# Graph network: typed attention, degree-normalised, gated and mean aggregation layers

A Trainium2 kernel in raw Bass, and a series of changes to it. Each change is traced through the code, then its result is given.

The kernel runs four graph layers over node tables kept in SBUF, taking edges in tiles of 128 and in quads of four tiles. For each quad the DVE builds a one-hot `S` by comparing `iota` with `REL`; the PE, except in layer 0's scores pass, aggregates with it into `PSA`, and `row_adder` adds those sums to the accumulator rows of the destination blocks. Layer 0 and the gated pass also turn the one-hot on the PE into `STP`, which lies in `PB[0]` and `PB[3]`, and the ACT copies it to `ST`. Four node projections transpose blocks into `PB[0]` and `PB[1]` and multiply into `PB[2]` and `PB[3]`. Counting semaphores per pass and per projection order the engines, and the DVE's `Chain` waits for the completion of each instruction passed through `c(...)`.

## The inputs

The reference program's inputs, by name, type and shape:

~~~text
x: float32 [6250, 128]
src: int32 [106250]
dst: int32 [106250]
edge_attr_128: float32 [106250, 128]
node_type_3: int32 [6250]
L0_gnn_global_context: float32 [64]
L0_gnn_Wk: float32 [3, 128, 128]
L0_gnn_Wq: float32 [3, 128, 128]
L0_gnn_Wv: float32 [3, 128, 128]
L0_gnn_rel_att: float32 [8, 16, 16]
L0_gnn_rel_msg: float32 [8, 16, 16]
L0_gnn_rel_pri: float32 [8]
L0_gnn_Wa: float32 [3, 128, 128]
L0_gnn_skip: float32 [3]
L0_gnn_ln_g: float32 [128]
L0_gnn_ln_b: float32 [128]
L0_gnn_film_w: float32 [64, 256]
L0_gnn_film_b: float32 [256]
L2_gnn_W_root: float32 [128, 128]
L2_gnn_b_root: float32 [128]
L2_gnn_W_msg: float32 [128, 128]
L2_gnn_W_src: float32 [128, 128]
L2_gnn_W_dst: float32 [128, 128]
L2_gnn_W_edge: float32 [128, 128]
L3_gnn_W_l: float32 [128, 128]
L3_gnn_b_l: float32 [128]
L3_gnn_W_r: float32 [128, 128]
L3_gnn_gamma: float32 [128]
L3_gnn_beta: float32 [128]
~~~

## The kernel

This version passes the check below. Parts that the changes do not touch are left out, as marked.

~~~python
import numpy as np
import concourse.bass as bass
from concourse import mybir
from contextlib import ExitStack
F32 = mybir.dt.float32
BF16 = mybir.dt.bfloat16
I32 = mybir.dt.int32
ALU = mybir.AluOpType
ACT = mybir.ActivationFunctionType
AX = mybir.AxisListType
P = 128
D = 128
HEADS = 8
DH = D // HEADS
TYPES = 3
CTX = 64
EPS = 1e-5
ALIGN = 16
QUAD = 4
RING = 4
DEEP = 8
UNROLL = 8
GROUP = 16
NEG = -1e30
PAD_NODE = 1 << 20
# ... lines 26 to 43 left out
def wait(eng, sem, value):
    if isinstance(value, int) and value <= 0:
        return
    eng.wait_ge(sem, value)
def build(nc, sz, a):
    NB, NS, T = sz.blocks, sz.slots, sz.tiles
    NQ, PARTS = sz.quads, sz.parts
    ctx = ExitStack()
    with ctx:
        def sb(name, shape, dt=F32):
            return ctx.enter_context(nc.sbuf_tensor(name, shape, dt))
        def sem(name):
            return ctx.enter_context(nc.semaphore(name))
        def dram(name, shape, dt=F32):
            return nc.dram_tensor(name, shape, dt, kind="Internal").ap()
# ... lines 59 to 63 left out
        X = sb("X", [P, NS, D])
        H = sb("H", [P, NS, D])
        QTR = sb("QTR", [P, NS * D])
        accw = NS * (D + HEADS + 1)
        fw = sz.span + 2
        ACCR = sb("ACCR", [P, max(NS * 2 * D, accw + 3 * sz.span)])
        FLG = sb("FLG", [P, max(PARTS * fw // 2, 2 * QUAD * 2 * D + T, 3 * T)])
        MV = sb("MV", [P, RING, QUAD, D])
        G = sb("G", [P, RING * QUAD * 2 * D])
        SCR = sb("SCR", [P, 3072])
        S = sb("S", [P, RING, QUAD, P])
        ST = sb("ST", [P, 2, QUAD, P])
        REL = sb("REL", [P, T])
        SRC = sb("SRC", [P, T], I32)
        BROW = sb("BROW", [1, T], I32)
        W = sb("W", [P, TYPES * 3 * D])
        ROWS = sb("ROWS", [P, 5, D])
        ident = sb("ident", [P, P])
        identb = sb("identb", [P, P], BF16)
        iota = sb("iota", [P, P])
        MASK = sb("MASK", [P, NS, TYPES])
        ALPHA = sb("ALPHA", [P, NS])
        DEG = sb("DEG", [P, NS])
        OUTDEG = sb("OUTDEG", [P, NS])
# ... lines 88 to 90 left out
        LASTK = sb("LASTK", [1, 8], I32)
        QT = QTR[:, 0:NS * D].rearrange("p (b d) -> p b d", d=D)
        acc0 = ACCR[:, 0:accw].rearrange("p (b d) -> p b d", d=D + HEADS + 1)
        acc1 = ACCR[:, 0:NS * D].rearrange("p (b d) -> p b d", d=D)
        acc2 = ACCR[:, 0:NS * 2 * D].rearrange("p (b d) -> p b d", d=2 * D)
        STATS = ACCR[:, 0:NS * 6].rearrange("p (b k) -> p b k", k=6)
        AT = ACCR[:, accw:accw + 2 * sz.span].rearrange("p (r g e) -> p r g e", r=2, e=P)
        FMAX = ACCR[:, accw + 2 * sz.span:accw + 3 * sz.span]
        flags = FLG[:, 0:PARTS * fw // 2].bitcast(BF16).rearrange("p (m j) -> p m j", m=PARTS)
        SROW = FLG[0:1, 2 * QUAD * 2 * D:2 * QUAD * 2 * D + T].bitcast(I32)
        RHS = FLG[:, 0:2 * QUAD * 2 * D].rearrange("p (r j d) -> p r j d", r=2, j=QUAD)
        G2 = G[:, :].rearrange("p (r j d) -> p r j d", r=RING, j=QUAD)
        G1 = G[:, :].rearrange("p (r j d) -> p r j d", r=DEEP, j=QUAD)
        PSA = ctx.enter_context(nc.psum_tensor("PSA", [P, 2, QUAD, 2 * D], F32))
        PB = [ctx.enter_context(nc.psum_tensor(f"PB{i}", [P, 512], F32)) for i in range(4)]
        STP = [PB[3 * r][:, 0:256].bitcast(BF16).rearrange("p (j e) -> p j e", j=QUAD) for r in range(2)]
        QD = [PB[1 + r][:, :].rearrange("p (j d) -> p j d", j=QUAD) for r in range(2)]
        HOP = PB[3][:, 3 * P:4 * P]
        dve_done = sem("dve_done")
        consts = sem("consts")
        def edge_sems(n):
            s = {"onehot_ready": sem(f"onehot_ready_{n}")}
            if n != "scores":
                s |= {k: sem(f"{k}_{n}") for k in ("agg_done", "rows_added")}
            if n != "messages":
                s["gathered"] = [sem(f"gathered{r}_{n}") for r in range(DEEP if n in ("degree", "mean") else RING)]
            return s
        block = ctx.enter_context(nc.Block())
        reg_note = "computed on the chip from the tile's position, always in range"
        def at(i, u, d, ring=RING):
            v = u + d
            i = i + v // UNROLL if v // UNROLL else i
            v %= UNROLL
            return i * UNROLL + v, v % ring, i * (UNROLL // ring) + v // ring, v
        def valid(q):
            return not isinstance(q, int) or 0 <= q < NQ
        def steps(eng, fn, trailing):
            for u in range(UNROLL):
# ... lines 129 to 137 left out
        LAG = sz.part_iters + 1
# ... lines 139 to 171 left out
        def group_of(i, u, d):
            v = u + d
            i = i + v // UNROLL if v // UNROLL else i
            return i * (UNROLL * QUAD // GROUP) + (v % UNROLL) // QUAD
        def CLINE(k):
            return W[0:1, TYPES * D + k * P:TYPES * D + (k + 1) * P]
        def has_block(b):
            return not isinstance(b, int) or 0 <= b < NS
        class Chain:
            def __init__(self, eng, s):
                self.eng, self.sem, self.n = eng, s, 0
            def __call__(self, ins):
                ins.then_inc(self.sem, 1)
                self.n += 1
                self.eng.wait_ge(self.sem, self.n)
        def bc(ap, shape, dim):
            return ap.unsqueeze(dim).to_broadcast(shape)
        c_ready = sem("consts_ready")
        dst_loaded = sem("dst_loaded")
# ... lines 191 to 231 left out
        NE = NB + 1
        flag_dmas = HEADS * (PARTS + 1) + 1
        NC = sz.cols
        WK = 3 * D
        TC = -(-sz.edges // P)
        DSTI = G[:, 0:TC].bitcast(I32)
        DSTF = G[:, T:T + TC]
        DSTK = G[:, T:2 * T]
        SRCW = G[:, 2 * T:3 * T].bitcast(I32).rearrange("p (c e) -> p c e", c=NC)
        DSTW = G[:, 3 * T:3 * T + NC * (P + 1)].bitcast(I32).rearrange("p (c e) -> p c e", c=NC)
        SRCF = SCR[:, 0:T].rearrange("p (c e) -> p c e", c=NC)
        RELF = SCR[:, T:2 * T].rearrange("p (c e) -> p c e", c=NC)
        JUNK = SCR[:, 2 * T:2 * T + TC]
        JUNKA = G[:, 2 * T:2 * T + TC]
        VAL = SCR[:, 2 * T:3 * T].rearrange("p (c e) -> p c e", c=NC)
        STARTS = SCR[:, 2 * T:2 * T + T // 2].bitcast(BF16).rearrange("p (c e) -> p c e", c=NC)
        DKF = DSTK.rearrange("p (c e) -> p c e", c=NC)
        KEYW = G[:, 0:T].rearrange("p (c e) -> p c e", c=NC)
        q0 = [0]
        def cut(n, dt=F32):
            v = QTR[:, q0[0]:q0[0] + n]
            q0[0] += n
            return v if dt == F32 else v.bitcast(dt)
        ON_ACT = NS * 3 // 5
        half = NE // 2
# ... lines 257 to 267 left out
        M = cut(NC * NE).rearrange("p (c b) -> p c b", c=NC)
        MD = cut(NC * NE).rearrange("p (c b) -> p c b", c=NC)
        thrI = cut(NE, I32)
        iotaI = cut(P, I32)
        NTI = cut(NS, I32)
        SKIP = cut(4)
        SIG = cut(4)
        PRI8 = cut(HEADS)
        SF = S[:, :, :, :].rearrange("p r j e -> p (r j e)")
        WKT = SF[:, 0:384].rearrange("p (t d) -> p t d", t=3)
        WVT = SF[:, 384:768].rearrange("p (t d) -> p t d", t=3)
        ATTB, MSGB = SF[:, 768:896], SF[:, 896:1024]
        FILMW = SF[0:CTX, 1024:1280]
        CTXB = SF[0:CTX, 1280:1408]
        CTXC = SF[0:CTX, 1408:1409]
        W3 = W[:, :].rearrange("p (t c) -> p t c", t=TYPES)
        WA = W[:, 0:TYPES * D].rearrange("p (t c) -> p t c", t=TYPES)
        PRI = ROWS[:, 0, :]
        MB = G[:, 0:2 * WK].rearrange("p (r t d) -> p r t d", r=2, t=3)
        HT = G[:, 2 * WK:4 * WK].rearrange("p (r t d) -> p r t d", r=2, t=3)
        STG = G[:, 4 * WK:4 * WK + 4 * D].rearrange("p (r d) -> p r d", r=2)
        def proj_sems(n):
            s = {k: sem(f"{k}_{n}") for k in ("placed", "turned", "copied", "multiplied", "evacuated", "inputs")}
            if n in ("typed_qkv", "gate_nodes"):
                s["stored"] = [sem(f"stored{r}_{n}") for r in range(2)]
            return s
        proj = [proj_sems(n) for n in ("typed_qkv", "typed_out", "gate_nodes", "sage")]
        proj_w = [
# ... lines 296 to 300 left out
        def pe_proj(pe, n):
            s, (ni, w, cols) = proj[n], proj_w[n]
            pe.wait_ge(s["inputs"], 1)
            def step(b, r):
                if has_block(b):
                    pe.wait_ge(s["placed"], b + 1)
                    wait(pe, s["copied"], b - 1)
                    for t in range(ni):
                        last = nc.tensor.transpose(PB[r][:, t * P:(t + 1) * P], MB[:, r, t, :], ident[:, :])
                    last.then_inc(s["turned"], 1)
                m = b - 1
                if has_block(m):
                    pe.wait_ge(s["copied"], m + 1)
                    wait(pe, s["evacuated"], m - 1)
                    for t in range(ni):
                        last = nc.tensor.matmul(PB[2 + (1 - r)][:, 0:cols], HT[:, 1 - r, t, :], w(t),
                                                start=t == 0, stop=t == ni - 1)
                    last.then_inc(s["multiplied"], 1)
            pairs(pe, step, 1)
        def act_proj(act, n):
            s, (ni, w, cols) = proj[n], proj_w[n]
            def step(b, r):
                act.wait_ge(s["turned"], b + 1)
                wait(act, s["multiplied"], b - 1)
                nc.scalar.copy(HT[:, r, 0:ni, :].rearrange("p t d -> p (t d)"),
                               PB[r][:, 0:ni * P]).then_inc(s["copied"], 1)
            pairs(act, step, 0)
        def dve_proj(dve, n):
            s = proj[n]
            dve.sem_inc(s["inputs"], 1)
            def copy(dst, src):
                return nc.vector.tensor_scalar(dst, src, 1.0, None, ALU.mult)
            def step(b, r):
                if has_block(b):
                    wait(dve, s["turned"], b - 1)
                if n == 3 and has_block(b):
                    copy(MB[:, r, 0:1, :], QT[:, bass.ds(b, 1), :])
                if n in (2, 3) and has_block(b):
                    copy(MB[:, r, n - 2:n - 1, :], H[:, bass.ds(b, 1), :]).then_inc(s["placed"], 1)
                if n in (0, 1) and has_block(b):
                    src = H if n == 0 else acc0
                    nc.vector.tensor_tensor(
                        MB[:, r, :, :], src[:, bass.ds(b, 1), 0:D].to_broadcast([P, 3, D]),
                        MASK[:, bass.ds(b, 1), :].rearrange("p o t -> p (o t)").unsqueeze(2).to_broadcast([P, 3, D]),
                        ALU.mult).then_inc(s["placed"], 1)
                m, rm = b - 2, r
                if has_block(m):
                    dve.wait_ge(s["multiplied"], m + 1)
                    ps = PB[2 + rm]
                    row = lambda tab: tab[:, bass.ds(m, 1), :].rearrange("p o d -> p (o d)")
                    if n == 1:
                        nc.vector.tensor_tensor(row(QT), row(QT), ps[:, 0:D], ALU.add).then_inc(s["evacuated"], 1)
                        return
                    if n == 3:
                        copy(row(QT), ps[:, 0:D]).then_inc(s["evacuated"], 1)
                        return
                    if n == 0:
                        nc.vector.tensor_tensor(row(QT), ps[:, 2 * D:3 * D], PRI, ALU.mult)
                    else:
                        copy(row(QT), ps[:, 2 * D:3 * D])
                        nc.vector.tensor_tensor(row(H), row(H), ps[:, 3 * D:4 * D], ALU.add)
                    half = m // 2 if isinstance(m, int) else None
                    if isinstance(m, int):
                        wait(dve, s["stored"][rm], half * 16)
                    else:
                        dve.wait_ge(s["stored"][rm], (m - rm) * 8)
                    copy(STG[:, rm, :], ps[:, 0:2 * D]).then_inc(s["evacuated"], 1)
            pairs(dve, step, 2)
            dve.wait_ge(s["evacuated"], NS)
        def sp_proj(sp, n):
            s = proj[n]
            def step(b, r):
                sp.wait_ge(s["evacuated"], b + 1)
                sp.dma_start(tab2[bass.ds(b * P, P), :], STG[:, r, :]).then_inc(s["stored"][r], 16)
# ... lines 375 to 387 left out
        PROD = SCR[:, 0:1024].rearrange("p (r j d) -> p r j d", r=2, j=QUAD)
        ABUF = SCR[:, 1024:1280].rearrange("p (r c) -> p r c", r=2)
        WMW = D + HEADS + 1
        WM = SCR[:, 1280:1280 + 2 * QUAD * WMW].rearrange("p (r j d) -> p r j d", r=2, j=QUAD)
        AE = SCR[:, 2400:2656].rearrange("p (r c) -> p r c", r=2)
        ATS = SCR[:, 2656:2912].rearrange("p (r e) -> p r e", r=2)
        LOH = SCR[:, 0:1024].bitcast(BF16).rearrange("p (r j c) -> p r j c", r=RING, j=QUAD)
        HIH = SCR[:, 1024:1024 + RING * QUAD * NS // 2].bitcast(BF16).rearrange("p (r j c) -> p r j c", r=RING, j=QUAD)
        LO = FLG[:, 0:T // 2].bitcast(BF16)
        HI = FLG[:, T // 2:T].bitcast(BF16)
        SRCPM = FLG[:, T:2 * T].bitcast(I32)
        SRCTMP = FLG[:, 2 * T:3 * T].bitcast(I32)
        PRE = SCR[:, 0:1024].rearrange("p (r j d) -> p r j d", r=2, j=QUAD)
        EA = SCR[:, 1024:3072].rearrange("p (r j e) -> p r j e", r=RING, j=QUAD)
        ATP = PB[3][:, 0:P]
        AEP = PB[3][:, P:2 * P]
        HISTP = PB[2][:, 0:NS]
        def registers(eng, row, q, most):
            _, values = nc.values_load_multi_w_load_instructions(
                row[0:1, bass.ds(q * QUAD, QUAD)], engines=[eng.engine], min_val=0, max_val=most,
                skip_runtime_bounds_check_because=reg_note)
            return values
        def pool_gathers(pool, n, rows, table):
            s = ps[n]
# ... lines 412 to 426 left out
        def _(pool):
            nc.gpsimd.memset(ident[:, :], 0.0).then_inc(consts, 1)
            pool.wait_ge(consts, 1)
            nc.gpsimd.affine_select(out=ident[:, :], in_=ident[:, :], compare_op=ALU.not_equal, fill=1.0,
                                    base=0, pattern=[[-1, P]], channel_multiplier=1)
            nc.gpsimd.iota(iotaI, pattern=[[1, P]], base=0, channel_multiplier=0)
            nc.gpsimd.iota(thrI, pattern=[[P, NE]], base=0, channel_multiplier=0)
            nc.gpsimd.iota(pI, pattern=[[0, 1]], base=0, channel_multiplier=1)
            nc.gpsimd.iota(cI, pattern=[[8, NC]], base=0, channel_multiplier=0).then_inc(c_ready, 1)
            pool.wait_ge(windows_known, 1)
            pool.sem_inc(may_gather, 1)
# ... lines 438 to 459 left out
            def each(out, x, y, op):
                nc.gpsimd.tensor_tensor(out, x, y, op).then_inc(pool_added, 1)
                steps_done[0] += 1
                pool.wait_ge(pool_added, steps_done[0])
            each(QT, H[:, :, :], ALPHA[:, :].unsqueeze(2).to_broadcast(node), ALU.mult)
            each(H[:, :, :], H[:, :, :], bc(ROWS[:, 3, :], node, 1), ALU.mult)
            each(X[:, :, :], X[:, :, :], H[:, :, :], ALU.add)
            each(X[:, :, :], X[:, :, :], bc(ROWS[:, 2, :], node, 1), ALU.add)
            pool.wait_ge(table_out, 16)
            pool_gathers(pool, 2, G1, tab1)
            pool.wait_ge(proj[2]["inputs"], 1)
            each(X[:, :, :], X[:, :, :], bc(ROWS[:, 0, :], node, 1), ALU.add)
            nc.gpsimd.memset(acc2, 0.0).then_inc(acc_cleared, 1)
            for r in range(2):
# ... lines 474 to 478 left out
            def step(i, u):
                q, slot, turn, _ = at(i, u, 0)
                wait(sp, gated["pre_done"], q - RING + 1)
                for j, first in enumerate(registers(sp, SROW, q, sz.edge_end)):
                    sp.dma_start(EA[:, slot, j, :], a["ea_t"][:, bass.ds(first, P)]).then_inc(ea_loaded[slot], 16)
# ... lines 484 to 486 left out
            def step(i, u, scores, messages):
                q, slot, turn, _ = at(i - LAG, u, 0)
                if messages and valid(q):
                    sp.wait_ge(mv_stored[slot], (turn + 1) * 16)
                    sp.sem_inc(may_move, 1)
                    wait(sp, weighted["weighted"], q - RING + 1)
                    sp.sem_inc(may_move, 1)
                    sp.dma_start(MV[:, slot, :, :].rearrange("p j d -> p (j d)"),
                                 mvd[bass.ds(q, 1), :, :].rearrange("o p f -> (o p) f")).then_inc(mv_loaded[slot], 16)
                q, slot, turn, _ = at(i, u, 0)
                if scores and valid(q):
                    sp.wait_ge(s["gathered"][slot], (turn + 1) * 64)
                    sp.sem_inc(may_move, 1)
                    sp.dma_start(mvd[bass.ds(q, 1), :, :].rearrange("o p (j d) -> (o p) j d", j=QUAD),
                                 G2[:, slot, :, D:2 * D]).then_inc(mv_stored[slot], 16)
            layer0_steps(sp, step)
        def row_bc(v, n):
            return v.rearrange("(o n) -> o n", o=1).to_broadcast([P, n])
        @block.sync
        def _(sp):
# ... lines 507 to 552 left out
            if left:
                sp.dma_start(a["out"][whole * P:sz.nodes, :], X[0:left, whole, :]).then_inc(out_stored, 16)
            sp.wait_ge(out_stored, 32 if left else 16)
        def bf_view(slot, j):
            return S[:, slot, j, :].bitcast(BF16)[:, 1::2]
        def pe_turn_onehot(pe, s, onehot, q, slot, par, banks):
            pe.wait_ge(onehot, q + 1)
# ... lines 560 to 570 left out
        def pe_plain(pe, n):
            s = ps[n]
            def step(i, u):
                q, slot, turn, v = at(i, u, 0)
                if n == 2:
                    pe.wait_ge(hist_ready, q + 1)
                    for j in range(QUAD):
                        first = isinstance(q, int) and q == 0 and j == 0
                        final = isinstance(q, int) and q == NQ - 1 and j == QUAD - 1
                        nc.tensor.matmul(HISTP, LOH[:, slot, j, :], HIH[:, slot, j, :], start=first, stop=final,
                                         skip_group_check=True)
                _, deep, round_, _ = at(i, u, 0, DEEP)
                pe.wait_ge(s["gathered"][deep], (round_ + 1) * 64)
                pe_agg(pe, n, q, slot, v % 2, lambda j: G1[:, deep, j, :], D)
            steps(pe, step, 0)
        @block.tensor
        def _(pe):
            pe.wait_ge(counted, half + 1)
            pe.wait_ge(counted_too, NE - half)
            nc.tensor.matmul(PB[0][:, 0:NE], ones, cnt, start=True, stop=True).then_inc(totals, 1)
            pe.wait_ge(w_loaded, 16 * 13)
            for t in range(TYPES):
                nc.tensor.matmul(PB[1][:, t * D:(t + 1) * D], WKT[:, t, :], ATTB, start=True, stop=True)
                nc.tensor.matmul(PB[2][:, t * D:(t + 1) * D], WVT[:, t, :], MSGB, start=True, stop=True)
            pe.wait_ge(film_in, 1)
            nc.tensor.matmul(PB[3][:, 0:2 * D], CTXB, FILMW, start=True, stop=True).then_inc(w_combined, 1)
            pe.wait_ge(tiles_masked, 1)
            for c in range(NC):
                for k, f in enumerate((RELF, SRCF)):
                    last = nc.tensor.transpose(PB[2 * k + c // 4][:, (c % 4) * P:(c % 4 + 1) * P], f[:, c, :], ident[:, :])
            last.then_inc(tiles_turned, 1)
            pe_proj(pe, 0)
# ... lines 603 to 606 left out
            def hop(lhs, rhs, dst):
                hops[0] += 1
                pe.wait_ge(hop_in, hops[0])
                nc.tensor.matmul(dst, lhs, rhs, start=True, stop=True).then_inc(hop_out, 1)
# ... lines 611 to 620 left out
            def step(i, u, scores, messages):
# ... lines 622 to 634 left out
                if scores and valid(q) and v % 4 == 3:
# ... lines 636 to 638 left out
                    if messages:
                        wait(pe, w["grp_copied"], (i - LAG) * 2 + (1 if u == 2 else 2))
                    nc.tensor.transpose(ATP, ABUF[:, (v // 4) % 2, :], ident[:, :]).then_inc(s["grp_turned"], 1)
                q, slot, turn, v = at(i - LAG, u, 0)
                if isinstance(i, int) and i in hooks[1:] and u == 4:
                    pe.wait_ge(rescaled, hooks.index(i))
                if messages and valid(q) and v % 4 == 0:
# ... lines 646 to 648 left out
                    if scores and not (isinstance(i, int) and i == sz.iters and u):
                        wait(pe, s["grp_copied"], i * 2 - 1 + (u > 0))
                    else:
                        wait(pe, s["grp_copied"], sz.groups)
                    nc.tensor.transpose(AEP, ATS[:, (v // 4) % 2, :], ident[:, :]).then_inc(w["grp_turned"], 1)
# ... lines 654 to 666 left out
            def step(i, u):
                q, slot, turn, v = at(i, u, -1)
                if valid(q):
                    blocks = registers(pe, BROW, q, NB)
                    pe.wait_ge(ea_loaded[slot], (turn + 1) * 64)
                    wait(pe, s["summed"], q - 1)
                    for j in range(QUAD):
                        nc.tensor.matmul(QD[v % 2][:, j, :], EA[:, slot, j, :], W[:, 4 * D:5 * D], start=j == 0, stop=False,
                                         skip_group_check=True)
                    pe.wait_ge(s["st_copied"], q + 1)
                    for j in range(QUAD):
                        last = nc.tensor.matmul(QD[v % 2][:, j, :], ST[:, v % 2, j, :],
                                                QT[:, bass.ds(blocks[j], 1), :].rearrange("p o d -> p (o d)"), start=False, stop=True,
                                                skip_group_check=True)
                    last.then_inc(s["pre_done"], 1)
                q, slot, turn, v = at(i, u, -3)
                if valid(q):
                    pe.wait_ge(s["multiplied"], q + 1)
                    pe_agg(pe, 3, q, slot, v % 2, lambda j: RHS[:, v % 2, j, :], 2 * D)
                q, slot, turn, v = at(i, u, 0)
                if valid(q):
                    pe_turn_onehot(pe, s, ps[3]["onehot_ready"], q, slot, v % 2, 2)
# ... lines 689 to 691 left out
        def act_copy_onehot(act, s, q, par, used, bank):
            act.wait_ge(s["st_turned"], q + 1)
            wait(act, used, q - 1)
            nc.scalar.copy(ST[:, par, :, :], STP[bank]).then_inc(s["st_copied"], 1)
        @block.scalar
        def _(act):
            turn_no = [0]
            roots = [0]
            def root(t):
                roots[0] += 1
                act.wait_ge(root_in, roots[0])
                nc.scalar.activation(t[:, :], t[:, :], ACT.Sqrt).then_inc(root_out, 1)
# ... lines 704 to 711 left out
            def count(b):
                nc.scalar.activation(JUNKA, DSTF, ACT.Sign, bias=thr_half[:, bass.ds(b, 1)], scale=-1.0,
                                     accum_out=cnt[:, bass.ds(b, 1)]).then_inc(counted_too, 1)
# ... lines 715 to 730 left out
            def ring_group(g):
                flat = AT.rearrange("p r g e -> p (r g e)")
                return flat[:, bass.ds((g % (2 * sz.chunk)) * P, P)]
            def step(i, u, scores, messages):
                q, slot, turn, v = at(i - LAG, u, -1)
                if messages and valid(q) and v % 4 == 0:
                    act.wait_ge(w["grp_turned"], group_of(i - LAG, u, -1) + 1)
                    wait(act, w["weighted"], q - QUAD)
                    nc.scalar.copy(AE[:, (v // 4) % 2, :], AEP).then_inc(w["grp_copied"], 1)
                q, slot, turn, v = at(i - LAG, u, -2)
                if messages and valid(q):
                    wait(act, ps[1]["agg_done"], q - 1)
                    wait(act, w["grp_copied"], group_of(i - LAG, u, -2) + 1)
                    nc.scalar.copy(WM[:, v % 2, :, D:D + HEADS],
                                   AE[:, (v // 4) % 2, (v % 4) * 32:(v % 4) * 32 + 32].rearrange("p (j h) -> p j h", j=QUAD)
                                   ).then_inc(w["prob_put"], 1)
                q, slot, turn, v = at(i, u, 0)
                if scores and valid(q):
                    act_copy_onehot(act, s, q, v % 2, s["q_spread"], 0)
                q, slot, turn, v = at(i, u, -3)
                if scores and valid(q) and v % 4 == 3:
                    g = group_of(i, u, -3)
                    act.wait_ge(s["grp_turned"], g + 1)
                    nc.scalar.copy(ring_group(g), ATP).then_inc(s["grp_copied"], 1)
                q, slot, turn, v = at(i - LAG, u, 0)
                if messages and valid(q) and v % 4 == 0:
                    g = group_of(i - LAG, u, 0)
                    wait(act, w["grp_turned"], g - 1)
                    nc.scalar.copy(ATS[:, (v // 4) % 2, :], ring_group(g)).then_inc(w["grp_staged"], 1)
# ... lines 760 to 768 left out
            def step(i, u):
                q, slot, turn, v = at(i, u, 0)
                if valid(q):
                    act_copy_onehot(act, s, q, v % 2, s["pre_done"], v % 2)
                q, slot, turn, v = at(i, u, -2)
                if valid(q):
                    act.wait_ge(s["summed"], q + 1)
                    wait(act, ps[3]["agg_done"], q - 1)
                    nc.scalar.activation(RHS[:, v % 2, :, D:2 * D], PRE[:, v % 2, :, :], ACT.Sigmoid).then_inc(s["gate_done"], 1)
            steps(act, step, 2)
            normalise(X, H, ACT.Relu)
            act_proj(act, 3)
            normalise(QT, QT, ACT.Identity)
            act.wait_ge(gelu_in, 1)
            nc.scalar.activation(QT, QT, ACT.Gelu).then_inc(gelu_out, 1)
        def plain(dve, n, onehot, row_adder):
            def step(i, u):
                q, slot, turn, v = at(i, u, -2)
                add = row_adder(n, acc1, D, q, v % 2)
                add(0)
                q, slot, turn, v = at(i, u, 0)
                if valid(q):
                    onehot(n, q, slot)
                add(1)
                if valid(q) and n == 2:
                    cols = bass.ds(q * QUAD, QUAD)
                    nc.vector.tensor_tensor(LOH[:, slot, :, :], bc(iota[:, :], [P, QUAD, P], 1),
                                            LO[:, cols].unsqueeze(2).to_broadcast([P, QUAD, P]), ALU.is_equal)
                add(2)
                if valid(q) and n == 2:
                    nc.vector.tensor_tensor(HIH[:, slot, :, :], bc(iota[:, 0:NS], [P, QUAD, NS], 1),
                                            HI[:, cols].unsqueeze(2).to_broadcast([P, QUAD, NS]), ALU.is_equal
                                            ).then_inc(hist_ready, 1)
                add(3)
            steps(dve, step, 2)
            dve.wait_ge(ps[n]["rows_added"], T)
        @block.vector
        def _(dve):
            c = Chain(dve, dve_done)
            v_ = nc.vector
            def onehot(n, q, slot):
                if n == 0:
                    wait(dve, scored["st_turned"], q - 1)
                elif n == 1:
                    wait(dve, ps[1]["agg_done"], q - 1)
                else:
                    wait(dve, ps[n]["agg_done"], q - RING + 1)
                return v_.tensor_tensor(S[:, slot, :, :], bc(iota[:, :], [P, QUAD, P], 1),
                                        REL[:, bass.ds(q * QUAD, QUAD)].unsqueeze(2).to_broadcast([P, QUAD, P]),
                                        ALU.is_equal).then_inc(ps[n]["onehot_ready"], 1)
            def row_adder(n, acc, width, q, par, on=True):
                s = ps[n]
                if not (on and valid(q)):
                    return lambda j: None
                blocks = registers(dve, BROW, q, NB)
                def add(j):
                    rows = acc[:, bass.ds(blocks[j], 1), :].rearrange("p o d -> p (o d)")
                    if j == 0:
                        dve.wait_ge(s["agg_done"], q + 1)
                    wait(dve, s["rows_added"], q * QUAD + j)
                    v_.tensor_tensor(rows, rows, PSA[:, par, j, 0:width], ALU.add).then_inc(s["rows_added"], 1)
                return add
            def layer_norm(src, dst, relu=True, by=None):
                for b in range(NS):
                    v_.bn_stats(STATS[:, b, :], src[:, b, :]).then_inc(stats_taken, 1)
                norms[0] += 1
                dve.wait_ge(stats_taken, norms[0] * NS)
                mean0, sq0, mean1, sq1 = (STATS[:, :, k] for k in (1, 2, 4, 5))
                c(v_.tensor_tensor(st2[:, :], mean0, mean1, ALU.subtract))
                c(v_.tensor_tensor(st1[:, :], mean0, mean1, ALU.add))
                c(v_.tensor_tensor(sq0, sq0, sq1, ALU.add))
                c(v_.scalar_tensor_tensor(st2[:, :], st2[:, :], 0.25, st2[:, :], ALU.mult, ALU.mult))
                c(v_.scalar_tensor_tensor(st2[:, :], sq0, 1.0 / D, st2[:, :], ALU.mult, ALU.add))
                c(v_.tensor_scalar(st2[:, :], st2[:, :], EPS, None, ALU.add))
                root(st2)
                if by is not None:
                    c(v_.tensor_tensor(st2[:, :], st2[:, :], by[:, :], ALU.mult))
                c(v_.scalar_tensor_tensor(st1[:, :], st1[:, :], -0.5, st2[:, :], ALU.mult, ALU.mult))
                dve.sem_inc(factors_known, 1)
                for b in range(ON_ACT, NS):
                    v_.tensor_scalar(dst[:, b, :], src[:, b, :], st2[:, b:b + 1], st1[:, b:b + 1],
                                     ALU.mult, ALU.add).then_inc(normed_too, 1)
                dve.wait_ge(normed_too, norms[0] * (NS - ON_ACT))
                if relu:
                    c(v_.tensor_scalar(dst[:, ON_ACT:NS, :], dst[:, ON_ACT:NS, :], 0.0, None, ALU.max))
                dve.wait_ge(normed, norms[0] * ON_ACT)
# ... lines 855 to 861 left out
            def over(ap):
                return ap.unsqueeze(2).to_broadcast(node)
            def vec(k):
                return bc(ROWS[:, k, :], node, 1)
            dve.wait_ge(c_ready, 1)
            c(v_.tensor_copy(iota[:, :], iotaI))
            c(v_.tensor_copy(thr, thrI))
            c(v_.tensor_scalar(thr_half, thr, -0.5, None, ALU.add))
# ... lines 870 to 881 left out
            dve.wait_ge(totals, 1)
            c(v_.tensor_copy(bf[:, 0:half], PB[0][:, 0:half]))
            c(v_.tensor_scalar(bf[:, half:NE], PB[0][:, half:NE], 0.5, float(P * TC) / 2, ALU.mult, ALU.add))
            c(v_.tensor_copy(bi, bf))
            c(v_.tensor_scalar(bi, bi, 4, 4, ALU.logical_shift_right, ALU.logical_shift_left))
# ... lines 887 to 904 left out
            for m in range(1, PARTS):
                c(v_.tensor_scalar(off, grp, float(m * sz.chunk), float((GROUP - 1) * sz.chunk), ALU.is_ge, ALU.mult))
                c(v_.tensor_tensor(tpos, tpos, off, ALU.add))
            c(v_.tensor_tensor(M, bc(cum, [P, NC, NE], 1), tpos.unsqueeze(2).to_broadcast([P, NC, NE]), ALU.is_le))
            c(v_.tensor_reduce(bt, M, AX.X, ALU.add))
            c(v_.tensor_scalar(bt, bt, -1.0, None, ALU.add))
            c(v_.tensor_tensor(MD, M, bc(delta, [P, NC, NE], 1), ALU.mult))
            c(v_.tensor_reduce(st, MD, AX.X, ALU.add))
            c(v_.scalar_tensor_tensor(st, tpos, float(P), st, ALU.mult, ALU.add))
# ... lines 914 to 932 left out
            dve.wait_ge(w_combined, 1)
            c(v_.tensor_copy(W3[:, :, 0:D], PB[1][:, 0:3 * D].rearrange("p (t d) -> p t d", t=3)))
            c(v_.tensor_copy(W3[:, :, D:2 * D], PB[2][:, 0:3 * D].rearrange("p (t d) -> p t d", t=3)))
            c(v_.tensor_tensor(ROWS[:, 3:5, :].rearrange("p a d -> p (a d)"), ROWS[:, 3:5, :].rearrange("p a d -> p (a d)"),
                               PB[3][:, 0:2 * D], ALU.add))
            dve.wait_ge(x_loaded, 16)
            layer_norm(X, H)
# ... lines 940 to 946 left out
            c(v_.tensor_scalar(KEYW, KEYW, -1.0, None, ALU.add))
            c(v_.tensor_copy(prev.unsqueeze(2), DSTW[:, :, 0:1]))
            c(v_.tensor_tensor(STARTS[:, :, 1:P], KEYW[:, :, 1:P], KEYW[:, :, 0:P - 1], ALU.not_equal))
            c(v_.tensor_tensor(STARTS[:, :, 0:1], KEYW[:, :, 0:1], prev.unsqueeze(2), ALU.not_equal))
            c(v_.tensor_scalar(STARTS, STARTS, NEG, None, ALU.mult))
            c(v_.tensor_copy(kI.unsqueeze(2), KEYW[:, :, P - 1:P]))
            c(v_.memset(flags[:, :, sz.span:sz.span + 1], NEG))
            dve.sem_inc(tiles_masked, 1)
            dve.wait_ge(tiles_turned, 1)
            for k, dst in enumerate((REL, SRC)):
                for h in range(-(-NC // 4)):
                    n = min(4, NC - 4 * h) * P
                    c(v_.tensor_copy(dst[:, 4 * h * P:4 * h * P + n], PB[2 * k + h][:, 0:n]))
            dve.wait_ge(tiles_stored, 64)
            dve_proj(dve, 0)
            c(v_.tensor_tensor(MASK[:, :, :], MASK[:, :, :], ALPHA[:, :].unsqueeze(2).to_broadcast([P, NS, TYPES]), ALU.mult))
            c(v_.tensor_scalar(ALPHA[:, :], ALPHA[:, :], -1.0, 1.0, ALU.mult, ALU.add))
            c(v_.tensor_tensor(ROWS[:, 1, :], ROWS[:, 1, :], ROWS[:, 3, :], ALU.mult))
            c(v_.tensor_tensor(ROWS[:, 2, :], ROWS[:, 2, :], ROWS[:, 3, :], ALU.mult))
            c(v_.tensor_tensor(ROWS[:, 2, :], ROWS[:, 2, :], ROWS[:, 4, :], ALU.add))
            s, w = scored, weighted
            c(v_.memset(WM[:, :, :, D + HEADS:D + HEADS + 1], 1.0))
            hops = [0]
            def hop():
                dve.sem_inc(hop_in, 1)
                hops[0] += 1
                dve.wait_ge(hop_out, hops[0])
            def to_row(column, dst):
                c(v_.tensor_copy(small[:, 0:1], column))
                hop()
                c(v_.tensor_copy(dst, HOP[0:1, :].rearrange("o (t h) -> o h t", h=HEADS)))
# ... lines 978 to 1026 left out
            def rescale(m):
# ... lines 1028 to 1031 left out
                c(v_.scalar_tensor_tensor(CLINE(4)[:, 34:35], CLINE(4)[:, 33:34], -float(P), CLINE(4)[:, 35:36], ALU.mult, ALU.add))
                c(v_.tensor_scalar(CLINE(5), iota[0:1, :], CLINE(4)[:, 34:35], None, ALU.is_equal))
                dve.wait_ge(scale_out, m)
                c(v_.tensor_scalar(CLINE(4)[:, 24:24 + HEADS], CLINE(4)[:, 24:24 + HEADS], -1.0, None, ALU.add))
# ... lines 1036 to 1083 left out
                    rescale(hooks.index(i))
                    dve.sem_inc(rescaled, 1)
            layer0_steps(dve, step, maxima)
            dve.sem_inc(w_free, 1)
            dve.wait_ge(ps[1]["rows_added"], T)
            c(v_.tensor_copy(DEG[:, :], acc0[:, :, D + HEADS:D + HEADS + 1].rearrange("p b o -> p (b o)")))
            probs = acc0[:, :, D:D + HEADS]
            c(v_.tensor_scalar(probs, probs, 0.5, None, ALU.max))
            c(v_.reciprocal(probs, probs))
            for h in range(HEADS):
                c(v_.tensor_tensor(acc0[:, :, h * DH:(h + 1) * DH], acc0[:, :, h * DH:(h + 1) * DH],
                                   acc0[:, :, D + h:D + h + 1].to_broadcast([P, NS, DH]), ALU.mult))
            dve.wait_ge(w_next, 16)
            dve.wait_ge(pool_added, 4)
            dve_proj(dve, 1)
            layer_norm(QT, QT, relu=False)
            c(v_.tensor_tensor(QT, QT, vec(1), ALU.mult))
            c(v_.tensor_tensor(X[:, :, :], X[:, :, :], QT, ALU.add))
            c(v_.tensor_scalar(ALPHA[:, :], DEG[:, :], 1.0, 1.0, ALU.add, ALU.max))
            root(ALPHA)
            layer_norm(X, H, by=ALPHA)
            dve.sem_inc(table_made, 1)
            c(v_.tensor_copy(acc1, H[:, :, :]))
            dve.wait_ge(hist_in, 16)
            c(v_.tensor_scalar(SRCTMP, SRCPM, P - 1, None, ALU.bitwise_and))
            c(v_.tensor_copy(LO, SRCTMP))
            c(v_.tensor_scalar(SRCTMP, SRCPM, 7, None, ALU.logical_shift_right))
            c(v_.tensor_copy(HI, SRCTMP))
            plain(dve, 2, onehot, row_adder)
            c(v_.tensor_scalar(OUTDEG[:, :], HISTP, 1.0, 1.0, ALU.add, ALU.max))
            root(OUTDEG)
            c(v_.tensor_tensor(acc1, acc1, over(OUTDEG[:, :]), ALU.mult))
            c(v_.tensor_tensor(X[:, :, :], X[:, :, :], acc1, ALU.add))
            layer_norm(X, H)
            dve.wait_ge(w_next, 16 * 7)
            dve_proj(dve, 2)
            dve.wait_ge(acc_cleared, 2)
            s = gated
            def step(i, u):
                q, slot, turn, v = at(i, u, -4)
                add = row_adder(3, acc2, 2 * D, q, v % 2)
                q, slot, turn, v = at(i, u, -3)
                if valid(q):
                    dve.wait_ge(s["gate_done"], q + 1)
                    v_.tensor_tensor(RHS[:, v % 2, :, 0:D], G2[:, slot, :, D:2 * D], RHS[:, v % 2, :, D:2 * D],
                                     ALU.mult).then_inc(s["multiplied"], 1)
                add(0)
                q, slot, turn, v = at(i, u, -2)
                if valid(q):
                    dve.wait_ge(s["pre_done"], q + 1)
                    dve.wait_ge(ps[3]["gathered"][slot], (turn + 1) * 64)
                    wait(dve, s["gate_done"], q - 1)
                    v_.tensor_tensor(PRE[:, v % 2, :, :], QD[v % 2], G2[:, slot, :, 0:D], ALU.add).then_inc(s["summed"], 1)
                add(1)
                q, slot, turn, v = at(i, u, 0)
                if valid(q):
                    onehot(3, q, slot)
                add(2)
                add(3)
            steps(dve, step, 4)
            dve.wait_ge(ps[3]["rows_added"], T)
            dve.wait_ge(pool_added, 5)
            norm, summed = acc2[:, :, D:2 * D], acc2[:, :, 0:D]
            c(v_.tensor_scalar(norm, norm, 1e-6, None, ALU.max))
            c(v_.reciprocal(norm, norm))
            c(v_.tensor_tensor(summed, summed, norm, ALU.mult))
            c(v_.tensor_tensor(summed, summed, H[:, :, :], ALU.add))
            c(v_.tensor_tensor(X[:, :, :], X[:, :, :], summed, ALU.add))
            layer_norm(X, H)
            dve.sem_inc(table_made, 1)
            c(v_.memset(acc1, 0.0))
            plain(dve, 4, onehot, row_adder)
            c(v_.tensor_scalar(st1[:, :], DEG[:, :], 1.0, None, ALU.max))
            c(v_.reciprocal(st1[:, :], st1[:, :]))
            c(v_.tensor_tensor(QT, acc1, over(st1[:, :]), ALU.mult))
            dve.wait_ge(w_next, 16 * 12)
            dve_proj(dve, 3)
            c(v_.tensor_tensor(QT, QT, vec(0), ALU.add))
            layer_norm(QT, QT, relu=False)
            c(v_.tensor_tensor(QT, QT, vec(1), ALU.mult))
            c(v_.tensor_tensor(QT, QT, vec(2), ALU.add))
            dve.sem_inc(gelu_in, 1)
            dve.wait_ge(gelu_out, 1)
            c(v_.tensor_tensor(X[:, :, :], X[:, :, :], QT, ALU.add))
            dve.sem_inc(x_final, 1)
def kernel(x, src, dst, edge_attr_128, node_type_3, **w):
    import concourse.bacc as _bacc
# ... lines 1171 to 1176 left out
    def padded(v, n, value):
        out = np.full((n,) + v.shape[1:], value, v.dtype)
        out[:v.shape[0]] = v
        return out
    def windows(v, value, before=0):
        v = np.concatenate([np.full(before, value, v.dtype), padded(v, sz.edge_end + P, value)])
        return cont(np.lib.stride_tricks.sliding_window_view(v, P + before)[::ALIGN])
    def by_head(m):
        out = np.zeros((D, D), m.dtype)
        for h in range(HEADS):
            out[h * DH:(h + 1) * DH, h * DH:(h + 1) * DH] = m[h]
        return out
    arrays = {
        "x": padded(x, rows, 0),
# ... lines 1191 to 1207 left out
    for name, v in arrays.items():
        feeds[f"in_{name}"] = cont(v)
        a[name] = nc.dram_tensor(f"in_{name}", v.shape, mybir.dt.from_np(v.dtype), kind="ExternalInput").ap()
    a["out"] = nc.dram_tensor("out_x", (sz.nodes, D), F32, kind="ExternalOutput").ap()
    build(nc, sz, a)
    return _run(nc, [feeds], core_ids=[0]).results[0]["out_x"]
~~~

## The check

Each version is built for the chip and then run in the instruction-level simulator with its race detector on. The run must end, and the outputs must be finite and agree with the reference within bounds. A version can fail by a data race (a PSUM bank conflict among them), a semaphore race, a deadlock, NaN or inf, wrong values, a read of memory that it has not written, or a refusal by the build. The simulator fills memory that was never written with NaN and refuses most reads of bytes that still belong to an earlier tile.

## Change 1, to the kernel above

~~~diff
--- before.py
+++ after.py
@@ -106,6 +106,7 @@
         STP = [PB[3 * r][:, 0:256].bitcast(BF16).rearrange("p (j e) -> p j e", j=QUAD) for r in range(2)]
         QD = [PB[1 + r][:, :].rearrange("p (j d) -> p j d", j=QUAD) for r in range(2)]
         HOP = PB[3][:, 3 * P:4 * P]
+        IOTAP = PB[0][:, 2 * P:3 * P]
         dve_done = sem("dve_done")
         consts = sem("consts")
         def edge_sems(n):
@@ -792,11 +793,11 @@
                 add(1)
                 if valid(q) and n == 2:
                     cols = bass.ds(q * QUAD, QUAD)
-                    nc.vector.tensor_tensor(LOH[:, slot, :, :], bc(iota[:, :], [P, QUAD, P], 1),
+                    nc.vector.tensor_tensor(LOH[:, slot, :, :], bc(IOTAP, [P, QUAD, P], 1),
                                             LO[:, cols].unsqueeze(2).to_broadcast([P, QUAD, P]), ALU.is_equal)
                 add(2)
                 if valid(q) and n == 2:
-                    nc.vector.tensor_tensor(HIH[:, slot, :, :], bc(iota[:, 0:NS], [P, QUAD, NS], 1),
+                    nc.vector.tensor_tensor(HIH[:, slot, :, :], bc(IOTAP[:, 0:NS], [P, QUAD, NS], 1),
                                             HI[:, cols].unsqueeze(2).to_broadcast([P, QUAD, NS]), ALU.is_equal
                                             ).then_inc(hist_ready, 1)
                 add(3)
@@ -1096,6 +1097,7 @@
             dve.wait_ge(w_next, 16)
             dve.wait_ge(pool_added, 4)
             dve_proj(dve, 1)
+            c(v_.tensor_copy(IOTAP, iota[:, :]))
             layer_norm(QT, QT, relu=False)
             c(v_.tensor_tensor(QT, QT, vec(1), ALU.mult))
             c(v_.tensor_tensor(X[:, :, :], X[:, :, :], QT, ALU.add))
~~~

The change places a copy of `iota` in PSUM as `IOTAP`, columns `2 * P:3 * P` of `PB[0]`, after `dve_proj(dve, 1)`, and compares against it for `LOH` and `HIH`. Two things are to be checked: whether every `PB[0]` access of that projection is finished before the copy, and whether the PE and ACT leave `PB[0]` alone until the last comparison in `plain` with `n == 2`.

`pe_proj` transposes block `b` into `PB[r]`, the ACT copies it out and raises `copied`, and the PE waits `pe.wait_ge(s["copied"], m + 1)` before the matmul that raises `multiplied`. The DVE waits `dve.wait_ge(s["multiplied"], m + 1)` for each `m` up to `NS - 1`, and `dve_proj` ends on `evacuated` at `NS`. All `NS` ACT copies are then complete, and so are the transposes they waited for. The copy into `IOTAP` meets no access to `PB[0]` in flight.

In the pass with `n == 2` the PE writes `HISTP`, which lies in `PB[2]`, and the sums that `row_adder` takes from `PSA`. The next transposes into `PB[0]` belong to projection 2, behind `pe.wait_ge(s["inputs"], 1)`. The DVE raises that count on entering `dve_proj(dve, 2)`, after `plain` and after `Chain` has waited for the later `OUTDEG` instruction. The ACT reads `PB[r]` only after `turned`, so it stands behind the same gate. `LO` and `HI` lie in SBUF, so each comparison has one PSUM input.

Verdict: it passes the check.

Result: the version passed the check.

## Change 2, on top of change 1

~~~diff
--- before.py
+++ after.py
@@ -814,7 +814,7 @@
                     wait(dve, ps[1]["agg_done"], q - 1)
                 else:
                     wait(dve, ps[n]["agg_done"], q - RING + 1)
-                return v_.tensor_tensor(S[:, slot, :, :], bc(iota[:, :], [P, QUAD, P], 1),
+                return v_.tensor_tensor(S[:, slot, :, :], bc(IOTAP if n in (2, 4) else iota[:, :], [P, QUAD, P], 1),
                                         REL[:, bass.ds(q * QUAD, QUAD)].unsqueeze(2).to_broadcast([P, QUAD, P]),
                                         ALU.is_equal).then_inc(ps[n]["onehot_ready"], 1)
             def row_adder(n, acc, width, q, par, on=True):
~~~

The change makes `onehot` compare `REL` against `IOTAP` instead of `iota` in the passes with `n` equal to 2 and 4. Two things are to be checked: whether columns `2 * P:3 * P` of `PB[0]` keep their values through `pe_proj(pe, 2)` and the gated pass's `STP[0]` transposes, and whether the PE and ACT stay out of `PB[0]` while either `plain` pass reads it.

For `n == 2`, `dve_proj` places one block, `MB[:, r, 0:1, :]`, and `pe_proj` puts block 0 in columns 0 to 127 of `PB[r]`. `STP[0]` is `PB[0][:, 0:256]`: four transposes of 128 bf16 fill its 256 words. `IOTAP` occupies columns 256 to 383. By the Trainium skill's page on PSUM, starting a group clears only status bits across the bank and leaves unwritten data readable, so the column numbers survive.

During `plain` with `n == 2` the PE's way back into `PB[0]` is `pe.wait_ge(s["inputs"], 1)` of projection 2, which the DVE raises after that pass. Before `plain(dve, 4, ...)` the DVE has waited `pre_done` up to `NQ`; the PE raises it after `pe.wait_ge(s["st_copied"], q + 1)`, so every `STP` turn and ACT copy is complete. Projection 3 has its own `inputs`, raised on entering `dve_proj(dve, 3)`, after `rows_added` reached `T`; the ACT then waits for `turned`. Neither pass shares the bank with another engine.

Verdict: it passes the check.

Result: the version passed the check.

## Change 3, on top of change 2

~~~diff
--- before.py
+++ after.py
@@ -797,7 +797,7 @@
                                             LO[:, cols].unsqueeze(2).to_broadcast([P, QUAD, P]), ALU.is_equal)
                 add(2)
                 if valid(q) and n == 2:
-                    nc.vector.tensor_tensor(HIH[:, slot, :, :], bc(IOTAP[:, 0:NS], [P, QUAD, NS], 1),
+                    nc.vector.tensor_tensor(HIH[:, slot, :, :], bc(iota[:, 0:NS], [P, QUAD, NS], 1),
                                             HI[:, cols].unsqueeze(2).to_broadcast([P, QUAD, NS]), ALU.is_equal
                                             ).then_inc(hist_ready, 1)
                 add(3)
@@ -1154,6 +1154,7 @@
             layer_norm(X, H)
             dve.sem_inc(table_made, 1)
             c(v_.memset(acc1, 0.0))
+            c(v_.tensor_copy(IOTAP, iota[:, :]))
             plain(dve, 4, onehot, row_adder)
             c(v_.tensor_scalar(st1[:, :], DEG[:, :], 1.0, None, ALU.max))
             c(v_.reciprocal(st1[:, :], st1[:, :]))
~~~

The change builds `HIH` from `iota` in SBUF again and writes `IOTAP` a second time just before `plain(dve, 4, ...)`. Two things are to be checked: whether the second write is ordered after the gated pass's last PE and ACT accesses to `STP[0]`, and whether `iota[:, 0:NS]` still holds the column numbers when `HIH` is built.

In the gated pass the DVE executes `dve.wait_ge(s["pre_done"], q + 1)` for each valid quad, so it passes the value `NQ`. The PE raises `pre_done` for quad `q` after `pe.wait_ge(s["st_copied"], q + 1)`, and the ACT raises `st_copied` with the copy out of `STP[bank]`, itself behind `act.wait_ge(s["st_turned"], q + 1)`. At `NQ` all turns into `STP[0]` and all copies from it are complete. The new write comes later in the DVE's stream, and `Chain` waits for it before the first `onehot` with `n` equal to 4.

`iota` is its own SBUF allocation, `sb("iota", [P, P])`, filled by `c(v_.tensor_copy(iota[:, :], iotaI))` with 0 to 127. The copy into `IOTAP` after `dve_proj(dve, 1)` takes its values from there, so the slice `iota[:, 0:NS]` equals `IOTAP[:, 0:NS]`. `hist_ready` still rides on the `HIH` instruction, behind `LOH` in the DVE's FIFO queue, so the PE's wait on it covers `LOH` too. `LOH` and `onehot` still read `PB[0]` in this pass, and the PE's next transposes into it wait for `inputs` of projection 2, which the DVE raises after the pass.

Verdict: it passes the check.

Result: the version passed the check.

## Change 4, on top of change 2

~~~diff
--- before.py
+++ after.py
@@ -793,7 +793,7 @@
                 add(1)
                 if valid(q) and n == 2:
                     cols = bass.ds(q * QUAD, QUAD)
-                    nc.vector.tensor_tensor(LOH[:, slot, :, :], bc(IOTAP, [P, QUAD, P], 1),
+                    nc.vector.tensor_tensor(LOH[:, slot, :, :], bc(iota[:, :], [P, QUAD, P], 1),
                                             LO[:, cols].unsqueeze(2).to_broadcast([P, QUAD, P]), ALU.is_equal)
                 add(2)
                 if valid(q) and n == 2:
@@ -1154,6 +1154,7 @@
             layer_norm(X, H)
             dve.sem_inc(table_made, 1)
             c(v_.memset(acc1, 0.0))
+            c(v_.tensor_copy(IOTAP, iota[:, :]))
             plain(dve, 4, onehot, row_adder)
             c(v_.tensor_scalar(st1[:, :], DEG[:, :], 1.0, None, ALU.max))
             c(v_.reciprocal(st1[:, :], st1[:, :]))
~~~

The change builds `LOH` from `iota` in SBUF again, leaves `HIH` on `IOTAP`, and copies `iota` into `IOTAP` once more before `plain(dve, 4, ...)`. Two things are to be checked: whether `iota` and `IOTAP` hold the same column numbers while `LOH` and `HIH` are built, and whether the new copy follows every gated-pass access to `PB[0]` by the PE and ACT.

`nc.gpsimd.iota(iotaI, pattern=[[1, P]], base=0, channel_multiplier=0)` gives 0 to 127 in every partition, and `c(v_.tensor_copy(iota[:, :], iotaI))` converts them to fp32. After `dve_proj(dve, 1)` all 128 columns are copied, fp32 to fp32, into `IOTAP`, and `Chain` waits for that. The PE's next transposes into `PB[0]` need `inputs` of projection 2, which the DVE raises after `plain` with `n == 2`. `LOH` and `HIH` therefore compare with the same numbers. Both inputs of `LOH` now lie in SBUF and start at partition 0, one quadrant.

The added copy follows the gated loop in the DVE's stream. That loop waits `pre_done` for every quad up to `NQ`; the PE raises it only after `st_copied` has reached `q + 1`, and the ACT copies only after `st_turned` has reached `q + 1`. No turn into `STP[0]` and no copy from it is outstanding when the DVE writes. `Chain` completes the write before `onehot` with `n` equal to 4 reads it.

Verdict: it passes the check.

Result: the version passed the check.

## Change 5, on top of change 2

~~~diff
--- before.py
+++ after.py
@@ -1154,6 +1154,7 @@
             layer_norm(X, H)
             dve.sem_inc(table_made, 1)
             c(v_.memset(acc1, 0.0))
+            c(v_.tensor_copy(IOTAP, iota[:, :]))
             plain(dve, 4, onehot, row_adder)
             c(v_.tensor_scalar(st1[:, :], DEG[:, :], 1.0, None, ALU.max))
             c(v_.reciprocal(st1[:, :], st1[:, :]))
~~~

The change copies `iota` into `IOTAP` once more, between the clearing of `acc1` and `plain(dve, 4, ...)`. Two things are to be checked: whether the semaphores order this DVE write to `PB[0]` after the gated pass's last transpose into `STP[0]` and ACT copy out of it, and whether nothing else writes `IOTAP` before the last `onehot` with `n == 4`.

Each quad of the gated pass goes through a chain: the PE turns its one-hot, the ACT waits `act.wait_ge(s["st_turned"], q + 1)`, copies `STP[bank]` and raises `st_copied`, and the PE waits `pe.wait_ge(s["st_copied"], q + 1)` before the matmuls whose last raises `pre_done`. The DVE waits `dve.wait_ge(s["pre_done"], q + 1)` for all `NQ` quads before its loop ends. The added copy stands after that loop, so the last transpose and the last ACT copy precede this write.

`Chain` then holds the DVE until the copy is complete. In the pass with `n == 4` the PE skips the `n == 2` branch with `HISTP`, and its sums go to `PSA`, from which `row_adder` reads them. Transposes of projection 3 wait for its `inputs`, which the DVE raises on entering `dve_proj(dve, 3)`, behind `dve.wait_ge(ps[n]["rows_added"], T)`. ACT reads for that projection wait for `turned`. `IOTAP` keeps 0 to 127 through the last `onehot`, with no other engine in the bank.

Verdict: it passes the check.

Result: the version passed the check.

## Change 6, on top of change 2

~~~diff
--- before.py
+++ after.py
@@ -814,7 +814,7 @@
                     wait(dve, ps[1]["agg_done"], q - 1)
                 else:
                     wait(dve, ps[n]["agg_done"], q - RING + 1)
-                return v_.tensor_tensor(S[:, slot, :, :], bc(IOTAP if n in (2, 4) else iota[:, :], [P, QUAD, P], 1),
+                return v_.tensor_tensor(S[:, slot, :, :], bc(IOTAP, [P, QUAD, P], 1),
                                         REL[:, bass.ds(q * QUAD, QUAD)].unsqueeze(2).to_broadcast([P, QUAD, P]),
                                         ALU.is_equal).then_inc(ps[n]["onehot_ready"], 1)
             def row_adder(n, acc, width, q, par, on=True):
@@ -960,6 +960,7 @@
                     c(v_.tensor_copy(dst[:, 4 * h * P:4 * h * P + n], PB[2 * k + h][:, 0:n]))
             dve.wait_ge(tiles_stored, 64)
             dve_proj(dve, 0)
+            c(v_.tensor_copy(IOTAP, iota[:, :]))
             c(v_.tensor_tensor(MASK[:, :, :], MASK[:, :, :], ALPHA[:, :].unsqueeze(2).to_broadcast([P, NS, TYPES]), ALU.mult))
             c(v_.tensor_scalar(ALPHA[:, :], ALPHA[:, :], -1.0, 1.0, ALU.mult, ALU.add))
             c(v_.tensor_tensor(ROWS[:, 1, :], ROWS[:, 1, :], ROWS[:, 3, :], ALU.mult))
@@ -1119,6 +1120,7 @@
             layer_norm(X, H)
             dve.wait_ge(w_next, 16 * 7)
             dve_proj(dve, 2)
+            c(v_.tensor_copy(IOTAP, iota[:, :]))
             dve.wait_ge(acc_cleared, 2)
             s = gated
             def step(i, u):
~~~

The change makes `onehot` read `IOTAP` in every pass and adds copies of `iota` into it after `dve_proj(dve, 0)` and `dve_proj(dve, 2)`. Two things are to be checked: whether the DVE's reads of `PB[0]` in layer 0 and the gated pass stay apart from PE and ACT accesses to `STP[0]`, and whether `IOTAP` holds `iota`'s values at every `onehot`.

In layer 0 the ACT empties every turned one-hot with `act_copy_onehot(act, s, q, v % 2, s["q_spread"], 0)`, so `STP[0]`, in `PB[0]`, serves each quad. `onehot` for quad 0 raises `onehot_ready` to 1, which satisfies `pe.wait_ge(onehot, q + 1)` and starts the PE's transposes into `PB[0]`. For quad 1 `onehot` calls `wait(dve, scored["st_turned"], q - 1)`; the value is 0 and `wait` returns at once. The DVE then reads `IOTAP` on 128 partitions while the PE writes the same bank.

The columns are disjoint, 0 to 255 against 256 to 383, but the Trainium skill's page on PSUM forbids two engines in one bank and quadrant at once, whatever the columns. The gated pass has the same clash at its start, since for quad 1 its `onehot` has no wait on `agg_done` (`q - RING + 1` is below 0) and neither the `gate_done` wait nor the `pre_done` wait ahead of it in the step is executed yet, so nothing covers the turn of quad 0 into `STP[0]`; layer 0 comes first.

The values would be right: a copy of `iota` follows each of projections 0, 1 and 2, and `STP[0]` ends before column 256. The unordered read is a data race.

Verdict: it fails with a data race.

Result: the version failed with a data race.

~~~text
PsumBankConflict: PSUM bank conflict (core 0): PE WRITE(PB0) and the earlier DVE READ(PB0) both use PSUM bank 4, partitions 0-31, and nothing orders them: the earlier instruction is DVE instruction #349 and engine PE is only synchronized with DVE instructions through #348. Two engines may not access one 2048-byte PSUM bank within the same 32-partition quadrant at the same time, reads included and whether or not their bytes overlap (here partitions 0-127 on DVE and 0-127 on PE): the bank is one single-ported RAM per partition and the hardware does not arbitrate. On trn2 the NEFF runs to completion and NRT reports TRAINIUM_NC_ERROR_TYPE_PSUM_COLLISION (NRT_EXEC_COMPLETED_WITH_ERR, code 1004), a colliding read can return corrupted data and a colliding Activation or DVE write is mostly dropped; measured for every pairing of a PE write, an Activation read or write and a DVE read or write in one block, clean across quadrants and across banks. Order the two with a semaphore wait, or put them on different banks. (neuron-cc's scheduler fences such pairs, in a pass concourse does not run; Tile serializes the accesses to each PSUM bank.)
[cut]
~~~

## Change 7, on top of change 2

~~~diff
--- before.py
+++ after.py
@@ -814,7 +814,7 @@
                     wait(dve, ps[1]["agg_done"], q - 1)
                 else:
                     wait(dve, ps[n]["agg_done"], q - RING + 1)
-                return v_.tensor_tensor(S[:, slot, :, :], bc(IOTAP if n in (2, 4) else iota[:, :], [P, QUAD, P], 1),
+                return v_.tensor_tensor(S[:, slot, :, :], bc(IOTAP, [P, QUAD, P], 1),
                                         REL[:, bass.ds(q * QUAD, QUAD)].unsqueeze(2).to_broadcast([P, QUAD, P]),
                                         ALU.is_equal).then_inc(ps[n]["onehot_ready"], 1)
             def row_adder(n, acc, width, q, par, on=True):
@@ -1119,6 +1119,7 @@
             layer_norm(X, H)
             dve.wait_ge(w_next, 16 * 7)
             dve_proj(dve, 2)
+            c(v_.tensor_copy(IOTAP, iota[:, :]))
             dve.wait_ge(acc_cleared, 2)
             s = gated
             def step(i, u):
~~~

The change makes `onehot` read `IOTAP` in every pass and adds a copy of `iota` into it after `dve_proj(dve, 2)`. Two things are to be checked: whether `IOTAP` holds `iota`'s values at the first `onehot` of each pass, layer 0 included, and whether the DVE's reads of `PB[0]` stay apart from PE and ACT accesses to `STP[0]`.

The copies of `iota` into `IOTAP` stand after `dve_proj(dve, 1)` and `dve_proj(dve, 2)`. Layer 0 runs between `dve_proj(dve, 0)` and `dve_proj(dve, 1)`. Projection 0 places three blocks in `MB`, and `pe_proj` puts block `t` at `t * P`, so block 2 lands on columns 256 to 383 of `PB[0]`. The first `onehot` of layer 0 compares with transposed node data. That is one fault, but it shows only when outputs are compared.

The second place breaks earlier, inside layer 0. `onehot` for quad 0 raises `onehot_ready` to 1; `pe.wait_ge(onehot, q + 1)` passes, and the PE transposes into `STP[0]`, the bank index 0 that the ACT's layer-0 copy names. For quad 1 `wait(dve, scored["st_turned"], q - 1)` has value 0 and returns without waiting. The DVE's read of `IOTAP` and the PE's write share `PB[0]` in all four quadrants with nothing between them, which the Trainium skill's page on PSUM calls a bank collision even at disjoint columns. The data race is met first.

Verdict: it fails with a data race.

Result: the version failed with a data race.

~~~text
PsumBankConflict: PSUM bank conflict (core 0): PE WRITE(PB0) and the earlier DVE READ(PB0) both use PSUM bank 4, partitions 0-31, and nothing orders them: the earlier instruction is DVE instruction #348 and engine PE is only synchronized with DVE instructions through #347. Two engines may not access one 2048-byte PSUM bank within the same 32-partition quadrant at the same time, reads included and whether or not their bytes overlap (here partitions 0-127 on DVE and 0-127 on PE): the bank is one single-ported RAM per partition and the hardware does not arbitrate. On trn2 the NEFF runs to completion and NRT reports TRAINIUM_NC_ERROR_TYPE_PSUM_COLLISION (NRT_EXEC_COMPLETED_WITH_ERR, code 1004), a colliding read can return corrupted data and a colliding Activation or DVE write is mostly dropped; measured for every pairing of a PE write, an Activation read or write and a DVE read or write in one block, clean across quadrants and across banks. Order the two with a semaphore wait, or put them on different banks. (neuron-cc's scheduler fences such pairs, in a pass concourse does not run; Tile serializes the accesses to each PSUM bank.)
[cut]
~~~
